# A change to a kernel

A Trainium2 kernel in raw Bass. Each change is traced through the code before it is run; then its result is given, and at the end why.

## The inputs

From the reference program:

~~~python
kernel_name = 'mk_gps_d1_gnn_r8_0906a6'
~~~

The reference program's inputs, by name, type and shape:

~~~text
x: float32 [12500, 256]
src: int32 [212500]
dst: int32 [212500]
L0_gnn_W1: float32 [256, 128]
L0_gnn_b1: float32 [128]
L0_gnn_W2: float32 [128, 256]
L0_gnn_b2: float32 [256]
L0_mix_W_qk: float32 [2, 256, 256]
L0_mix_b_qk: float32 [2, 256]
L0_mix_W_v: float32 [256, 256]
L0_mix_b_v: float32 [256]
L0_mix_gamma: float32 [256]
L0_mix_beta: float32 [256]
L0_ffn_attention_mask: float32 [8, 1, 1, 512]
L0_ffn_wr: float32 [256, 1]
L0_ffn_br: float32 [1]
L0_ffn_w1: float32 [256, 1024]
L0_ffn_b1: float32 [1024]
L0_ffn_w2: float32 [1024, 256]
L0_ffn_b2: float32 [256]
~~~

## The kernel

This version passes the check below. Parts that the changes do not touch are left out, as marked.

~~~python
import concourse.bass as bass
from concourse import mybir
from contextlib import ExitStack
import math
def gps_layer_kernel(nc, x, src, dst, W1, b1, W2, b2, W_qk, b_qk, W_v, b_v, gamma, beta, attention_mask, wr, br,
                     w1, fb1, w2, fb2, out):
    f32, bf16, i32, i16 = mybir.dt.float32, mybir.dt.bfloat16, mybir.dt.int32, mybir.dt.int16
    ALU, ACT, AX = mybir.AluOpType, mybir.ActivationFunctionType, mybir.AxisListType
    ds = bass.ds
    P = 128
    N, D = x.shape
    F = W1.shape[1]
    HID = w1.shape[1]
    E = src.shape[0]
    TILES = math.ceil(N / P)
    TWOS = TILES // 2
    LAST = N - (TILES - 1) * P
    KD, KH = D // P, HID // P
    HALF = 8
    PAIR = 2 * HALF
    PAIRS = 4 * math.ceil(math.ceil(E / (PAIR * P)) / 4)
# ... lines 22 to 32 left out
    CHUNKS = PAIRS * PAIR
# ... lines 34 to 41 left out
    LANES = UNIT * PAIR // LANE
    TABLE1_PARTS = [(g * GROUP, (g + 1) * GROUP) for g in range(GROUPS - 1)]
    TABLE1_PARTS += [(TILES - GROUP, TILES - GROUP // 2), (TILES - GROUP // 2, TILES)]
    CTL_TILE = 4 * ROW // F
    KSEL = max(1, int(0.5 * N)) - 1
    EPS = 1e-5
    assert D == KD * P and F == P and HID == KH * P and GROUPS * GROUP == TILES and PAIRS <= P
    assert DEG_GROUPS * UNITS * UNIT == PAIRS and 1 < DEG_GROUPS < GROUPS - 2
    assert LEAD < XT_BUFS and 4 * ROW + 26 * PAIRS <= F * TILES and UNITS <= GROUP and ALL_UNITS % 2 == 0 and UNITS + GROUP <= ALL_UNITS and SUB >= WIN
    assert 0 < EDGES_IN_LAST <= ROW and PAD_NODE >= N and 2 * TWOS == TILES and 2 < TWOS
    assert HALF < LAST_CHUNKS and PAIRS % 2 == 0 and TILES // 2 + 1 < PAIRS // 2 - 1
    ctx = ExitStack()
    with ctx:
        def sb(name, shape, dt=f32):
            return ctx.enter_context(nc.sbuf_tensor(name, shape, dt))
        def sem(name):
            return ctx.enter_context(nc.semaphore(name))
        table = [nc.dram_tensor(f"table{i}", [TILES * P, F], f32).ap() for i in range(2)]
        base_rows = nc.dram_tensor("base_rows", [TILES * P, D], f32).ap()
        xs = sb("xs", [P, TILES, D])
        acc = sb("acc", [P, TILES + 1, F])
        indices = sb("indices", [P, CHUNKS + 2 * SETS * PAIR])
        src_idx = indices[:, 0:CHUNKS // 2].bitcast(i16)
        dst_of = indices[:, CHUNKS // 2:CHUNKS].bitcast(i16)
        idx_now = indices[:, CHUNKS:CHUNKS + 2 * SETS * PAIR].bitcast(i32).rearrange("p (a c) -> p a c", a=2)
        folded = sb("folded", [P, KD * F + (KD + 3) * D + 2 * P])
# ... lines 68 to 73 left out
        gW1 = folded[:, 0:KD * F].rearrange("p (k f) -> p k f", k=KD)
        Pmix, rest = folded[:, KD * F:KD * (F + D)].rearrange("p (k d) -> p k d", k=KD), KD * (F + D)
        gW2, crow, wrrow = (folded[:, rest + i * D:rest + (i + 1) * D] for i in range(3))
        from_base, below_base = (folded[:, rest + 3 * D + i * P:rest + 3 * D + (i + 1) * P] for i in range(2))
        b1row = sb("b1row", [P, F])
# ... lines 79 to 83 left out
        base_col = sb("base_col", [P, 2 * PAIRS])
        sm = sb("sm", [P, 64])
        ARENA = 12160
        arena = sb("arena", [P, ARENA])
        at = [0]
        def carve(*dims, dt=f32, start=None):
            if start is not None:
                at[0] = start
            n = math.prod(dims)
            words = n if dt not in (bf16, i16) else n // 2
            v = arena[:, at[0]:at[0] + words]
            at[0] += words
            assert at[0] <= ARENA, at[0]
            if dt != f32:
                v = v.bitcast(dt)
            names = " ".join("abcd"[:len(dims)])
            sizes = {"abcd"[i]: dims[i] for i in range(len(dims))}
            return v if len(dims) == 1 else v.rearrange(f"p ({names}) -> p {names}", **sizes)
        oh_r = carve(OH_BUFS, LANES, SUB * LANE, dt=bf16, start=0)
        oh_q = carve(OH_BUFS, LANES, WIN * LANE, dt=bf16)
        wide_r = carve(2, HALF, SUB, dt=bf16, start=0)
        wide_q = carve(2, HALF, SUBS * TILES, dt=bf16)
# ... lines 106 to 114 left out
        ones_row = carve(P)[0:1, :]
        mean_of = carve(P)
        statsA = carve(GROUP, 6)
        mean2, ssq, dif = carve(GROUP), carve(GROUP), carve(GROUP)
        iota_n = carve(P)
# ... lines 120 to 131 stand in the diff
        En = carve(2, KD, P)
        behind_En = at[0]
        GT = carve(KD, D, start=of_keys)
        lam = carve(KD, D)
# ... lines 136 to 143 stand in the diff
        x1 = carve(D)
        ln = carve(D)
        base = carve(D)
        aggs = carve(F)
        H = carve(KH, P)
# ... lines 149 to 162 left out
        before = carve(TILES)
        selw = carve(TILES)
        zer = carve(TILES)
        selection_end = at[0]
        assert selection_end <= PAIR * F and PAIRS % 2 == 0
# ... lines 168 to 174 left out
        acc_slots = TILES * F // (HG * D)
        arena_slots = (ARENA - selection_end) // (HG * D)
        SLOTS = acc_slots + 2 + arena_slots
        assert SLOTS == STEPS and indices.shape[1] == HG * D and folded.shape[1] == HG * D
# ... lines 179 to 182 left out
        in_arena = arena[:, ARENA - arena_slots * HG * D:ARENA].rearrange("p (s j d) -> p s j d", s=arena_slots, j=HG)
# ... lines 184 to 187 left out
        rrow = accf[0:1, 4 * ROW:4 * ROW + 26 * PAIRS].rearrange("p (r n) -> p r n", r=13)
        low_row = rrow[:, 5, PAIRS:PAIRS + ALL_UNITS]
        low_of = carve(ALL_UNITS, start=ARENA - PAIRS)
        steps32 = carve(SUBS * TILES, start=ARENA - PAIRS - SUBS * TILES)
        stats = sb("stats", [P, 6])
# ... lines 193 to 200 stand in the diff
        both = wts
        ramp2 = bank[7][:, 0:2 * P]
        def h1_slot(n):
            return bank[XT_BUFS + n % H1_SLOTS][:, 0:F]
        s_tail_zero = sem("x_tail_zeroed")
# ... lines 206 to 243 left out
        s_gath = [[sem(f"gathered{h}_{k}") for k in range(HALF // 2)] for h in range(4)]
        s_S = [[sem(f"S_ready{i}_{h}") for h in range(2)] for i in range(2)]
        s_sum = [[sem(f"visit_summed{i}_{h}") for h in range(2)] for i in range(2)]
        s_fl = [[sem(f"visit_added{i}_{h}") for h in range(2)] for i in range(2)]
        s_xb = [sem(f"extra_base_ready{i}") for i in range(2)]
        s_xS = [sem(f"extra_S_ready{i}") for i in range(2)]
        s_xsum = [sem(f"extra_visit_summed{i}") for i in range(2)]
        s_xfl = [sem(f"extra_visit_added{i}") for i in range(2)]
# ... lines 252 to 260 left out
        s_mE = sem("mix_exps_ready")
        s_mET = sem("mix_exps_transposed")
        s_mEe = sem("mix_exps_evacuated")
        s_mG = sem("mix_sums_ready")
# ... lines 265 to 270 stand in the diff
        s_aggs = sem("agg_scaled")
        s_dxn = sem("ff_xn_ready")
        s_dT = sem("ff_first_transposed")
        s_dTe = sem("ff_first_evacuated")
# ... lines 275 to 302 left out
        def bc(ap, shape):
            return ap.broadcast_to(shape)
        own_table = "the kernel's own control table holds no other"
        def within(eng, value, least, most):
            return eng.snap(nc.s_assert_within(value, least, most, skip_runtime_bounds_check_because=own_table))
        def control_words(engine_type, g, first, n):
            _, words = nc.values_load_multi_w_load_instructions(
                ctl[0:1, ds(g, 1), first:first + n].rearrange("p a c -> p (a c)"), engines=[engine_type], min_val=0,
                max_val=(1 << 31) - 1, skip_runtime_bounds_check_because=own_table)
            return words
        def places(eng, word):
            return [(within(eng, (word >> (16 * h + 7)) & (P - 1), 0, TILES - 1),
                     within(eng, (word >> (16 * h)) & (P - 1), 0, P - 1)) for h in range(2)]
        def next_turns(eng, word):
            return [within(eng, (word >> (16 + 8 * h)) & (P - 1), 0, P - 1) for h in range(2)]
        def stage(eng, word, k):
            rel = eng.snap(word >> (8 * k))
            return within(eng, rel & 0x7F, 0, TILES - 1), eng.snap((rel >> 7) & 1)
        def extra_steps(eng, engine_type, g, word):
            begin = nc.values_load(ctl[0:1, ds(g, 1), 3:4].rearrange("p a c -> p (a c)"), engines=[engine_type],
                                   min_val=0, max_val=2 * (TILES + 1) * PAIRS)
            begin = eng.snap(begin)
            windows = [within(eng, (word >> (8 * h)) & 0xFF, 1, TILES) for h in range(2)]
            return [(begin, windows[0]), (eng.snap(begin + windows[0] + 1), windows[1])]
        @block.sync
        def _(sp):
# ... lines 329 to 346 left out
            sp.dma_start(xs[0:LAST, TILES - 1, :], x[(TILES - 1) * P:N, :]).then_inc(s_xtail, 16)
# ... lines 348 to 362 left out
            with sp.Fori(0, TILES) as t:
                sp.wait_ge(s_fin, t + 1)
                sp.dma_start(table_t[1][:, ds(t, 1), :], acc[:, ds(t, 1), :]).then_inc(s_tab2, 16)
# ... lines 366 to 369 left out
            with sp.Fori(0, TILES) as t:
                sp.wait_ge(s_base, t + 1)
                sp.dma_start(base_t[:, ds(t, 1), :], base.rearrange("p (a d) -> p a d", a=1)).then_inc(s_basew, 16)
# ... lines 373 to 400 left out
        def _(pool):
# ... lines 402 to 408 left out
            pool.iota(iota_n, [[1, P]], base=0, channel_multiplier=0,
# ... lines 410 to 413 left out
            pool.affine_select(out=from_base[:, :], in_=from_base[:, :], compare_op=ALU.is_ge, fill=0.0, base=1 - P,
                               pattern=[[1, P]], channel_multiplier=1).then_inc(s_masks, 1)
            pool.affine_select(out=below_base[:, :], in_=below_base[:, :], compare_op=ALU.is_ge, fill=0.0, base=P - 2,
                               pattern=[[-1, P]], channel_multiplier=-1).then_inc(s_masks, 1)
            pool.iota(steps32, [[1, SUBS * TILES]], base=0, channel_multiplier=0,
                      allow_small_or_imprecise_dtypes=True).then_inc(s_const, 1)
            pool.iota(lanes32, [[1, SUB], [0, LANE]], base=0, channel_multiplier=0,
# ... lines 421 to 423 left out
            pool.tensor_scalar(q_by_lane, lanes32[:, 0:WIN * LANE], float(SUB), None, ALU.mult).then_inc(s_const, 1)
# ... lines 425 to 428 left out
            def next_indices(gg):
                pool.tensor_copy(idx_now[:, gg % 2, :], src_idx[:, gg * SETS * PAIR:(gg + 1) * SETS * PAIR])\
                    .then_inc(s_idx, 1)
            def gather_layer(layer):
                for gg in range(sets):
                    pool.wait_ge(s_idx, layer * sets + gg + 1)
                    for i in range(SETS):
                        for h in range(2):
                            pool.wait_ge(s_sum[layer][h], gg * SETS + i + 1)
                            quarter = 2 * (i % 2) + h
                            real = HALF if gg * SETS + i < PAIRS - 1 else min(HALF, LAST_CHUNKS - h * HALF)
                            for k in range(real):
                                c = i * PAIR + h * HALF + k
                                pool.indirect_dma_start(
                                    ring[:, quarter * HALF + k, :], None, table[layer],
                                    bass.IndirectOffsetOnAxis(ap=idx_now[:, gg % 2, c:c + 1], axis=0),
                                ).then_inc(s_gath[quarter][k // 2], 16)
                        if i == 1 and gg + 1 < sets:
                            next_indices(gg + 1)
            pool.wait_ge(s_eTe, 2 * (PAIR // 4))
# ... lines 449 to 455 left out
        def _(act):
            act.dma_start(gW1[:, :, :], W1.rearrange("(k p) f -> p k f", p=P)).then_inc(s_w1, 16)
            for e in range(2):
                for b in range(PAIR // 4):
                    i = e * (PAIR // 4) + b
                    act.wait_ge(s_eT, i + 1)
                    view = bank[i % 2][:, 0:4 * PAIRS].rearrange("p (c g) -> p g c", g=PAIRS)
                    to = (dst_of if e == 0 else src_idx)[:, 0:CHUNKS].rearrange("p (g c) -> p g c", c=PAIR)
                    act.activation(to[:, :, 4 * b:4 * b + 4], view, ACT.Copy).then_inc(s_eTe, 1)
            def evacuate_x(n):
# ... lines 466 to 468 left out
                act.activation(xTA[:, n % XT_BUFS, :], bank[n % XT_BUFS][:, 0:D], ACT.Copy).then_inc(s_TAe, 1)
# ... lines 470 to 489 left out
                if n >= behind:
                    evacuate_h1(n - behind)
                    if (n - behind) % GROUP == GROUP // 3 and (n - behind) // GROUP + 1 < GROUPS:
                        deviations((n - behind) // GROUP + 1)
# ... lines 494 to 500 stand in the diff
                act.wait_ge(s_mG, t + 1)
                for j in range(2):
                    tile = 2 * t + j if isinstance(t, int) else act.snap(t * 2 + j)
                    last = act.activation(xn[:, j, :], xs[:, ds(tile, 1), :].rearrange("p a d -> p (a d)"), ACT.Identity,
                                          bias=nmr[:, ds(tile, 1)], scale=rstd[:, ds(tile, 1)])
                last.then_inc(s_mxn, 1)
                act.wait_ge(s_mT, t + 1)
                act.activation(xT.rearrange("p k n -> p (k n)"), pT[:, :], ACT.Copy).then_inc(s_mTe, 1)
                act.wait_ge(s_mb, t + 1)
                act.activation(sm[:, 22:24], sm[:, 20:22], ACT.Exp)
                for k in range(KD):
                    last = act.activation(ET[:, k, 0:n], pK[:, 2 * k * P:2 * k * P + n], ACT.Exp, bias=sm[:, 24 + k:25 + k],
                                          accum_out=sm[:, 26 + k:27 + k])
                last.then_inc(s_mE, 1)
                act.wait_ge(s_mET, t + 1)
                act.activation(En.rearrange("p j k n -> p (j k n)"), pE[:, :], ACT.Copy).then_inc(s_mEe, 1)
# ... lines 517 to 522 stand in the diff
            act.wait_ge(s_m3, 2)
            act.activation(sm[:, 34:36], sm[:, 32:34], ACT.Sqrt, bias=epscol[:, 0:1]).then_inc(s_m2, 1)
            act.wait_ge(s_m1, 4)
            act.activation(Pmix[:, :, :].rearrange("p k d -> p (k d)"), pG[:, :], ACT.Copy).then_inc(s_m2, 1)
            act.wait_ge(s_mixed, 1)
            def ff_xn(t):
                act.activation(xnD, xs[:, ds(t, 1), :].rearrange("p a d -> p (a d)"), ACT.Identity,
                               bias=nmr[:, ds(t, 1)], scale=rstd[:, ds(t, 1)]).then_inc(s_dxn, 1)
            def ff_of_tile(t, following):
                act.wait_ge(s_dT, t + 1)
                act.activation(T3.rearrange("p k n -> p (k n)"), pT[:, 0:3 * P], ACT.Copy).then_inc(s_dTe, 1)
# ... lines 534 to 538 left out
                act.activation(T3[:, 0:KD, :].rearrange("p k n -> p (k n)"), pT[:, 0:D], ACT.Copy).then_inc(s_lTe, 1)
# ... lines 540 to 546 left out
            with act.Fori(0, TILES - 1) as t:
                ff_of_tile(t, act.snap(t + 1))
# ... lines 549 to 558 left out
        def _(pe):
            pe.wait_ge(s_const, 5)
            pe.wait_ge(s_w1, 16)
            for k in range(KD):
                last = nc.tensor.matmul(bank[4][:, 0:F], mean_of, gW1[:, k, :], start=(k == 0), stop=(k == KD - 1))
            last.then_inc(s_mean, 1)
            def transpose_edges(e):
                pe.wait_ge((s_rowsf, s_srcf)[e], 1)
                rows = (dst_rows, src_rows)[e]
                for b in range(PAIR // 4):
                    i = e * (PAIR // 4) + b
                    if i >= 2:
                        pe.wait_ge(s_eTe, i - 1)
                    for c in range(4):
                        k = 4 * b + c
                        last = nc.tensor.transpose(bank[i % 2][:, c * PAIRS:(c + 1) * PAIRS],
# ... lines 575 to 578 left out
            for i in range(4):
                last = nc.tensor.transpose(bank[6][0:1, i * P:i * P + PAIRS], rng[0:PAIRS, i:i + 1],
# ... lines 581 to 583 left out
            nc.tensor.matmul(bank[6][:, 0:ALL_UNITS], ones_row, low_row, start=True, stop=True)\
              .then_inc(s_low, 1)
            nc.tensor.matmul(bank[6][:, P:P + 2 * PAIRS], ones_row, rrow[:, 12, :], start=True, stop=True)\
              .then_inc(s_low, 1)
            transpose_edges(1)
            pe.wait_ge(s_eTe, 2 * (PAIR // 4))
            pe.wait_ge(s_w1c, 1)
            def transposes_a(n):
# ... lines 592 to 597 left out
                for k in range(KD):
                    last = nc.tensor.transpose(bank[n % XT_BUFS][:, k * P:(k + 1) * P], xs[:, n, k * P:(k + 1) * P],
# ... lines 600 to 609 left out
            def first_columns(g):
                first = g * UNITS // 2
                n = ((g + 1) * UNITS - 1) // 2 - first + 1
                _, words = nc.values_load_multi_w_load_instructions(
                    cols_row[0:1, first:first + n], engines=[mybir.EngineType.PE], min_val=0, max_val=(1 << 31) - 1)
                cols = []
                for w in words:
                    w = pe.snap(w)
                    for col in (w & 0xFFF, w >> 12):
                        cols.append(pe.snap(nc.s_assert_within(
                            pe.snap(col), 0, SUBS * TILES - 1,
                            skip_runtime_bounds_check_because="the kernel's own table of columns holds no other")))
                return cols[g * UNITS % 2:]
            def degrees_of_unit(u, col):
                pe.wait_ge(s_oh, u + 1)
                window = pDeg[0:SUB, ds(col, WIN)]
                for c in range(UNIT * PAIR):
# ... lines 627 to 630 left out
            def degrees_in_full(gg, first, last_gg):
                for par in range(2):
                    pe.wait_ge(s_oh, gg * 2 + par + 1)
                    for c in range(HALF):
                        last = nc.tensor.matmul(pDeg[0:SUB, 0:SUBS * TILES], wide_r[:, par, c, :], wide_q[:, par, c, :],
                                                start=(first and par == 0 and c == 0),
                                                stop=(last_gg and par == 1 and c == HALF - 1))
# ... lines 638 to 648 left out
            with pe.Else():
                degrees_in_full(0, True, False)
                with pe.Fori(1, PAIRS - 1) as gg:
# ... lines 652 to 657 left out
                    transposes_a(n)
                if n >= LEAD:
                    h1_a(n - LEAD)
            def held(value):
                return value if isinstance(value, int) else pe.snap(value)
# ... lines 663 to 669 stand in the diff
                        before[k]()
                    if k >= chunks:
                        continue
# ... lines 673 to 691 stand in the diff
                pe.wait_ge(s_mxn, t + 1)
                for j in range(2):
                    for k in range(KD):
                        last = nc.tensor.transpose(pT[:, (2 * k + j) * P:(2 * k + j + 1) * P],
                                                   xn[:, j, k * P:(k + 1) * P], ident[:, :])
                last.then_inc(s_mT, 1)
            def mix_keys(t, e):
                if e == 0:
                    pe.wait_ge(s_mTe, t + 1)
                for k in range(KD):
                    last = nc.tensor.matmul(pK[:, 2 * e * P:2 * (e + 1) * P], Wk[:, k, e * P:(e + 1) * P], xT[:, k, :],
# ... lines 703 to 705 left out
            def mix_2(t):
                pe.wait_ge(s_mE, t + 1)
                for j in range(2):
                    for k in range(KD):
                        last = nc.tensor.transpose(pE[:, (j * KD + k) * P:(j * KD + k + 1) * P],
                                                   ET[:, k, j * P:(j + 1) * P], ident[:, :])
                last.then_inc(s_mET, 1)
            def mix_3(t):
                pe.wait_ge(s_mEe, t + 1)
                for k in range(KD):
                    for j in range(2):
                        last = nc.tensor.matmul(pG[:, k * D:(k + 1) * D], En[:, j, k, :], xn[:, j, :],
                                                start=(j == 0), stop=(j == 1))
# ... lines 719 to 725 stand in the diff
                gg1 = held(gg * 32 + 32)
                g1 = held(g + 1)
                _, extra = control_words(mybir.EngineType.PE, g, 1, 2)
                extra_visits(0, gg1, g, par, extra, last_pair)
                if mixing and par == 0:
                    visit(0, gg1, g1, 2 * par, {6: lambda: mix_1(gg)})
                    visit(0, gg1, g1, 2 * par + 1, {4: lambda: mix_keys(gg, 0), 6: lambda: mix_keys(gg, 1)})
                elif mixing:
                    visit(0, gg1, g1, 2 * par, {6: lambda: mix_2(gg)})
                    visit(0, gg1, g1, 2 * par + 1, {4: lambda: mix_3(gg)})
                else:
                    visit(0, gg1, g1, 2 * par, {}, last_pair)
                    visit(0, gg1, g1, 2 * par + 1, {}, last_pair)
            with pe.Fori(0, TILES // 2) as gg:
                for par in range(2):
                    pair_of_layer_1(gg, par, True)
            pe.wait_ge(s_m3, 1)
            for c in range(KD):
                for k in range(KD):
# ... lines 745 to 750 stand in the diff
                                               ident[:, :])
            last.then_inc(s_m1, 1)
            pe.wait_ge(s_m2, 1)
            for c in range(KD):
                for k in range(KD):
                    last = nc.tensor.matmul(pE[:, c * D:(c + 1) * D], GT[:, k, c * P:(c + 1) * P], Wv[:, k, :],
                                            start=(k == 0), stop=(k == KD - 1))
            last.then_inc(s_m1, 1)
            for par in range(2):
                pair_of_layer_1(TILES // 2, par, False)
            pe.wait_ge(s_m3, 3)
            for k in range(KD):
                for c in range(KD):
                    last = nc.tensor.matmul(pG[:, k * D:(k + 1) * D], WqT[:, c, k * P:(k + 1) * P], lam[:, c, :],
                                            start=(c == 0), stop=(c == KD - 1))
            last.then_inc(s_m1, 1)
            for c in range(KD):
                last = nc.tensor.matmul(pT[:, 0:D], bqb[:, c, :], lam[:, c, :], start=(c == 0), stop=(c == KD - 1))
            last.then_inc(s_m1, 1)
            with pe.Fori(TILES // 2 + 1, PAIRS // 2 - 1) as gg:
                for par in range(2):
                    pair_of_layer_1(gg, par, False)
            for par in range(2):
                pair_of_layer_1(PAIRS // 2 - 1, par, False, last_pair=(par == 1))
            pe.wait_ge(s_mixed, 1)
            pe.wait_ge(s_fw, 32)
            def ff_1(t):
                pe.wait_ge(s_dxn, t + 1)
                pe.wait_ge(s_aggs, t + 1)
                nc.tensor.transpose(pT[:, 0:P], aggs, ident[:, :])
                for k in range(KD):
                    last = nc.tensor.transpose(pT[:, (k + 1) * P:(k + 2) * P], xnD[:, k * P:(k + 1) * P], ident[:, :])
# ... lines 783 to 790 left out
            def ff_2(t):
                pe.wait_ge(s_ln, t + 1)
                for k in range(KD):
                    last = nc.tensor.transpose(pT[:, k * P:(k + 1) * P], ln[:, k * P:(k + 1) * P], ident[:, :])
# ... lines 795 to 818 left out
            def pair_of_layer_2(gg, par, last_pair=False):
                g = gg * 2 + par
                gg1 = held(gg * 32 + (32 + 32 * (PAIRS // 2)))
                g1 = held(g + 1)
                flags, extra = control_words(mybir.EngineType.PE, g, 1, 2)
                (t0, f0), (t1, f1) = (stage(pe, flags, k) for k in range(2))
                extra_visits(1, gg1, g, par, extra, last_pair)
                visit(1, gg1, g1, 2 * par,
                      {1: lambda: of_tile(f1, ff_3, t1, 0), 4: lambda: of_tile(f1, ff_3, t1, 1),
                       6: lambda: of_tile(f0, ff_1, t0)}, last_pair)
                visit(1, gg1, g1, 2 * par + 1,
                      {0: lambda: of_tile(f0, ff_mixed, t0), 4: lambda: of_tile(f0, ff_2, t0),
                       6: lambda: of_tile(f0, ff_hidden, t0, 0)}, last_pair)
                of_tile(f0, ff_hidden, t0, 1)
            with pe.Fori(0, PAIRS // 2 - 1) as gg:
                for par in range(2):
# ... lines 835 to 837 left out
            flags, = control_words(mybir.EngineType.PE, PAIRS, 1, 1)
# ... lines 839 to 855 left out
            for i in range(1 + len(ROUNDS)):
                pe.wait_ge(s_part, i + 1)
                nc.tensor.matmul(bank[2][:, 0:CAND], ones_m, part, start=True, stop=True).then_inc(s_cnt, 1)
# ... lines 859 to 865 left out
            nc.tensor.matmul(bank[4][:, 0:1], ones_m, sm[:, 51:52], start=True, stop=True).then_inc(s_cnt, 1)
        @block.vector
        def _(dve):
# ... lines 869 to 883 left out
            dve.wait_ge(s_eTe, PAIR // 4)
# ... lines 885 to 902 left out
            def scales_of_group(g):
# ... lines 904 to 907 left out
                dve.tensor_tensor(both[:, gs], rstd[:, gs], dinv[:, gs], ALU.mult).then_inc(s_both, 1)
# ... lines 909 to 966 left out
            def in_full(gg, first):
                for par in range(2):
                    if not first:
                        dve.wait_ge(s_ohu, gg * 2 + par - 1)
                    one_hots(((wide_r[:, par], r16, SUB), (wide_q[:, par], q32, SUBS * TILES)),
                             ds(gg * PAIR + par * HALF, HALF), HALF)
            def control_table():
# ... lines 974 to 997 left out
                link(dve.scalar_tensor_tensor(tmp_r, flag_r, 128.0, rel_r, ALU.mult, ALU.add))
                link(dve.scalar_tensor_tensor(done_w, tmp_r[:, 0:PAIRS + 1], 256.0, tmp_r[:, 1:PAIRS + 2], ALU.mult,
# ... lines 1000 to 1012 left out
                link(dve.scalar_tensor_tensor(both_r, cnt2[:, :, 1], 256.0, cnt2[:, :, 0], ALU.mult, ALU.add))
                link(dve.tensor_tensor(both_r, both_r, some_r, ALU.mult))
                link(dve.tensor_copy(words(2, PAIRS), both_r))
                link(dve.tensor_tensor(steps_r, cnt2[:, :, 0], cnt2[:, :, 1], ALU.add))
                link(dve.scalar_tensor_tensor(steps_r, steps_r, 2.0, some_r, ALU.add, ALU.mult))
# ... lines 1018 to 1027 left out
            with dve.Else():
                steps[0] = links_before
                dve.tensor_scalar(q32, q32, 1.0 / SUB, None, ALU.mult).then_inc(s_bn, 1)
                dve.wait_ge(s_bn, 1)
                in_full(0, True)
                with dve.Fori(1, PAIRS) as gg:
# ... lines 1034 to 1051 left out
            dve.memset(sm[:, 16:18], -3.0e38)
            dve.memset(sm[:, 18:20], 0.0)
            link(dve.memset(Gs, 0.0))
            dve.wait_ge(s_small, 16 * 11)
            dve.wait_ge(s_tab1, 16 * len(TABLE1_PARTS))
# ... lines 1057 to 1078 stand in the diff
                        base = sm[:, 61:62]
                        dve.tensor_copy(base, base_col[:, ds(g * 2 + h, 1)]).then_inc(s_xb[layer], 1)
# ... lines 1081 to 1102 stand in the diff
                dve.scalar_tensor_tensor(a, a, di, b1row[:, :], ALU.mult, ALU.add).then_inc(s_fin0, 1)
                dve.wait_ge(s_fin0, t + 1)
                dve.tensor_scalar(a, a, 0.0, di, ALU.max, ALU.mult).then_inc(s_fin, 1)
            def mix_1(t, n):
                k = [0]
# ... lines 1108 to 1112 left out
                step(dve.tensor_reduce(sm[:, 28:30], pK[:, :].rearrange("p (k n) -> p k n", k=KD)[:, :, 0:n], AX.X,
# ... lines 1114 to 1120 left out
            def mix_3(t):
                dve.wait_ge(s_mE, t + 1)
                dve.tensor_tensor(sm[:, 18:20], sm[:, 18:20], sm[:, 22:24], ALU.mult).then_inc(s_mch2, 1)
                dve.wait_ge(s_mch2, t + 1)
                dve.tensor_tensor(sm[:, 18:20], sm[:, 18:20], sm[:, 26:28], ALU.add)
                dve.wait_ge(s_mG, t + 2)
                for k in range(KD):
# ... lines 1128 to 1171 stand in the diff
                link(dve.bn_stats(stats2[:, c, :], lam[:, c, :]))
                link(dve.bn_aggr(mv[:, :], stats2[:, c, :]))
# ... lines 1174 to 1181 stand in the diff
            link(dve.tensor_tensor(sm[:, 36:38], sm[:, 36:38], sm[:, 34:36], ALU.mult))
            link(dve.tensor_tensor(sm[:, 36:38], sm[:, 10:12], sm[:, 36:38], ALU.subtract))
            for c in range(KD):
# ... lines 1185 to 1202 stand in the diff
            class Chain:
                PER = 7
                def __init__(self, k=0):
                    self.k = k
                def step(self, t, ins):
                    self.k += 1
                    assert self.k <= Chain.PER
                    ins.then_inc(s_dch, 1)
                    dve.wait_ge(s_dch, t * Chain.PER + self.k)
            def ff_1(t, ch):
                ch.step(t, dve.tensor_scalar(aggs, acc[:, ds(t, 1), :].rearrange("p a f -> p (a f)"), dinv[:, ds(t, 1)],
                                             None, ALU.mult))
                dve.sem_inc(s_aggs, 1)
                ch.step(t, dve.tensor_tensor(x1, xs[:, ds(t, 1), :].rearrange("p a f -> p (a f)"), crow[:, :],
                                             ALU.add))
                dve.sem_inc(s_passed, 1)
            def ff_norm(t, ch):
# ... lines 1220 to 1226 left out
                dve.tensor_scalar(ln, x1, mv[:, 0:1], sm[:, 41:42], ALU.subtract, ALU.mult).then_inc(s_ln, 1)
            def ff_route(t, ch):
                dve.wait_ge(s_ln, t + 1)
                dve.wait_ge(s_basew, t * 16 + 16)
                dve.tensor_tensor(base, x1, ln, ALU.add).then_inc(s_base, 1)
                dve.wait_ge(s_base, t + 1)
                ch.step(t, dve.tensor_tensor_reduce(out=x1, in0=ln, in1=wrrow[:, :], scale=1.0, scalar=0.0,
                                                    op0=ALU.mult, op1=ALU.add, accum_out=sm[:, 42:43]))
                ch.step(t, dve.tensor_tensor(sm[:, 43:44], sm[:, 42:43], brcol[:, :], ALU.add))
                dve.tensor_copy(wts[:, ds(t, 1)], sm[:, 43:44])
                assert ch.k == Chain.PER
            def ff_3(t):
                rows = xs[:, ds(t, 1), :].rearrange("p a f -> p (a f)")
# ... lines 1240 to 1242 left out
                dve.tensor_scalar(rows, rows, sm[:, 43:44], None, ALU.mult).then_inc(s_wd, 1)
            def ff_route_and_3(t):
                ff_route(t, Chain(Chain.PER - 2))
                ff_3(t)
            def pair_of_layer_2(g, last=False):
                g1, g3 = (g + 1, g + 3) if isinstance(g, int) else (dve.snap(g + 1), dve.snap(g + 3))
                now, flags, extra = control_words(mybir.EngineType.DVE, g, 0, 3)
# ... lines 1250 to 1272 stand in the diff
                for i, (b, n) in enumerate(ROUNDS):
                    for c in range((1 << n) - 1):
                        dve.memset(steps_of[:, i, c:c + 1].bitcast(i32), (c + 1) << b)
                link(dve.memset(zer, 0.0))
                link(dve.tensor_tensor_scan(lower, ident[:, :], bc(zer[:, 0:1], [P, P]), 0.0, ALU.add, ALU.add))
                link(dve.tensor_tensor(lower, lower, ident[:, :], ALU.subtract))
                link(dve.tensor_scalar(sm[:, 57:58], lower[:, LAST:LAST + 1], 1.0, 3.0e38, ALU.subtract, ALU.mult))
            pair_of_layer_2(0)
            with dve.Fori(1, PAIRS - 1) as g:
# ... lines 1282 to 1284 left out
            flags, = control_words(mybir.EngineType.DVE, PAIRS, 1, 1)
            (tend, _), (t1, f1) = (stage(dve, flags, k) for k in range(2))
            dve.wait_ge(s_fl[1][1], PAIRS)
            with dve.If(f1 > 0):
                ff_route_and_3(t1)
            def leftover(t, before):
                ch = Chain()
                ff_1(t, ch)
                if before is not None:
                    ff_3(before)
# ... lines 1295 to 1297 left out
            with dve.If(tend + 1 < TILES):
                with dve.Fori(tend + 1, TILES) as t:
# ... lines 1300 to 1303 left out
            link(dve.tensor_tensor(wts[:, TILES - 1:TILES], wts[:, TILES - 1:TILES], lower[:, LAST:LAST + 1], ALU.mult))
# ... lines 1305 to 1308 left out
            link(dve.tensor_scalar(sm[:, 55:56], bank[2][:, 0:1], float(KSEL), None, ALU.is_ge))
            link(dve.tensor_scalar(sm[:, 58:59], sm[:, 55:56], 2.0, -1.0, ALU.mult, ALU.add))
            link(dve.tensor_scalar(sm[:, 56:57], sm[:, 55:56], float(KSEL - (N - KSEL + 1)), float(N - KSEL + 1),
                                   ALU.mult, ALU.add))
            link(dve.tensor_scalar(ws, wts[:, :], sm[:, 58:59], None, ALU.mult))
            link(dve.tensor_tensor(ws[:, TILES - 1:TILES], ws[:, TILES - 1:TILES], lower[:, LAST:LAST + 1], ALU.mult))
            link(dve.tensor_tensor(ws[:, TILES - 1:TILES], ws[:, TILES - 1:TILES], sm[:, 57:58], ALU.add))
            for i, (b, n) in enumerate(ROUNDS):
                m = (1 << n) - 1
                link(dve.tensor_tensor(cand_i[:, 0:m], steps_of[:, i, 0:m].bitcast(i32), bc(key_i, [P, m]),
# ... lines 1319 to 1326 left out
                link(dve.tensor_scalar(cand[:, 0:m], bank[2][:, 0:m], sm[:, 56:57], 0.0, ALU.is_ge, ALU.add,
                                       accum_out=rb))
                link(dve.tensor_scalar(add_i, rb, float(1 << b), None, ALU.mult))
                link(dve.tensor_tensor(key_i, key_i, add_i, ALU.bitwise_or))
            link(dve.tensor_scalar(key, key, sm[:, 58:59], None, ALU.mult))
# ... lines 1332 to 1337 left out
            link(dve.tensor_copy(colsum, bank[2][:, 0:TILES]))
            link(dve.tensor_tensor_scan(before, colsum, zer, 0.0, ALU.add, ALU.add))
            link(dve.tensor_tensor(before, before, colsum, ALU.subtract))
            link(dve.tensor_tensor(before, before, bank[3][:, 0:TILES], ALU.add))
            link(dve.tensor_scalar(sm[:, 59:60], bank[4][:, 0:1], -1.0, float(KSEL), ALU.mult, ALU.add))
            link(dve.scalar_tensor_tensor(selw, before, sm[:, 59:60], eq, ALU.is_lt, ALU.mult))
# ... lines 1344 to 1346 left out
            def selected_rows(i):
                for j in range(ON_DVE):
                    t = i * HG + j
                    last = dve.scalar_tensor_tensor(slots[i][:, j, :], xs[:, t, :], selw[:, t:t + 1],
                                                    slots[i][:, j, :], ALU.mult, ALU.add)
# ... lines 1352 to 1385 left out
~~~

## The check

Each version is built for the chip and then run in the instruction-level simulator with its race detector on. The run must end, and the outputs must be finite and agree with the reference within bounds. A version can fail by a data race, a semaphore race, a deadlock, NaN or inf, wrong values, a read of memory that it has not written, or a refusal by the build. The simulator fills memory that was never written with NaN and refuses most reads of bytes that still belong to an earlier tile.

## Change 1, to the kernel above

~~~diff
--- before.py
+++ after.py
@@ -120,12 +120,13 @@
         lanes32 = carve(SUB * LANE)
         assert at[0] <= ARENA - PAIRS - SUBS * TILES
         ring = carve(2 * PAIR, F, start=0)
-        S = carve(2, HALF, P)
+        S_even = carve(2, HALF, P)
         after_S = at[0]
-        Wk = carve(KD, D)
+        S_odd = carve(2, HALF, P, start=ARENA - 2 * HALF * P)
+        Wk = carve(KD, D, start=after_S)
         Wv = carve(KD, D)
-        Wq = carve(KD, D)
         xn = carve(2, D)
+        Wq = xn
         of_keys = at[0]
         xT = carve(KD, 2 * P)
         ET = carve(KD, 2 * P)
@@ -136,8 +137,11 @@
         WqT = carve(KD, D)
         assert at[0] == behind_En
         Gs = carve(KD, D)
+        bqb = Gs[:, 0, :].rearrange("p (k n) -> p k n", k=KD)
         bvrow = carve(D)
-        bqb = carve(KD, P)
+        assert at[0] <= ARENA - 2 * HALF * P
+        def S_of(layer, par, h):
+            return (S_odd if layer == 0 and par == 1 else S_even)[:, h]
         fw1 = carve(KD, HID, start=after_S)
         fw2 = carve(KH, D)
         xnD = gW1[:, :, :].rearrange("p k f -> p (k f)")
@@ -193,8 +197,9 @@
         stats2 = sb("stats2", [P, 2, 6])
         mv = sb("mv", [P, 2])
         bank = [ctx.enter_context(nc.psum_tensor(f"bank{i}", [P, 512], f32)) for i in range(8)]
-        visit_sum = [bank[0], bank[1]]
-        pT, pK, pE, pG = bank[2], bank[3], bank[4], bank[5]
+        def visit_sum(layer, par, h):
+            return bank[(4, 6)[h] if layer == 0 and par == 1 else h][:, 0:F]
+        pT, pK, pE, pG = bank[2], bank[3], bank[2], bank[5]
         pY1, pY = bank[3], bank[4]
         pH = [bank[5], bank[6]]
         pDeg = bank[7]
@@ -265,6 +270,7 @@
         s_mu = sem("mix_sums_added")
         s_mch2 = sem("mix_sum_chain")
         s_mz = sem("mix_weights_loaded")
+        s_wq = sem("query_weights_loaded")
         s_m1, s_m2, s_m3 = sem("lambda_pe"), sem("lambda_evacuated"), sem("lambda_dve")
         s_mixed = sem("mixer_folded")
         s_fw = sem("ff_weights_loaded")
@@ -494,7 +500,6 @@
             act.wait_ge(s_small, 16 * 11)
             act.wait_ge(s_tab1, 16 * len(TABLE1_PARTS))
             act.dma_start(Wk, W_qk[1].rearrange("(k p) e -> p k e", p=P)).then_inc(s_mz, 16)
-            act.dma_start(Wq, W_qk[0].rearrange("(k p) e -> p k e", p=P)).then_inc(s_mz, 16)
             act.dma_start(Wv, W_v.rearrange("(k p) e -> p k e", p=P)).then_inc(s_mz, 16)
             act.dma_start(bvrow, row(b_v)).then_inc(s_mz, 16)
             def mix(t, n):
@@ -517,6 +522,8 @@
             with act.Fori(0, TWOS - 1) as t:
                 mix(t, 2 * P)
             mix(TWOS - 1, P + LAST)
+            act.wait_ge(s_mG, TWOS + 1)
+            act.dma_start(Wq, W_qk[0].rearrange("(k p) e -> p k e", p=P)).then_inc(s_wq, 16)
             for i, (dsts, srcs) in enumerate(((GT, pT), (WqT, pK))):
                 act.wait_ge(s_m1, i + 1)
                 act.activation(dsts.rearrange("p k d -> p (k d)"), srcs[:, :], ACT.Copy).then_inc(s_m2, 1)
@@ -663,7 +670,8 @@
             def missing(quarter, k):
                 of_last = quarter * HALF - PAIR + k
                 return sum(c >= LAST_CHUNKS for c in (of_last, of_last + 1))
-            def sum_half(layer, h, quarter, gg1, before, last_pair):
+            def sum_half(layer, quarter, gg1, before, last_pair):
+                par, h = quarter // 2, quarter % 2
                 chunks = min(HALF, LAST_CHUNKS - h * HALF) if last_pair else HALF
                 for k in range(HALF):
                     if k in before:
@@ -673,19 +681,19 @@
                     if k % 2 == 0:
                         less = 16 * missing(quarter, k) * (layer + last_pair)
                         pe.wait_ge(s_gath[quarter][k // 2], held(gg1 - less) if less else gg1)
-                    last = nc.tensor.matmul(visit_sum[h][:, 0:F], S[:, h, k, :], ring[:, quarter * HALF + k, :],
+                    last = nc.tensor.matmul(visit_sum(layer, par, h), S_of(layer, par, h)[:, k, :], ring[:, quarter * HALF + k, :],
                                             start=(k == 0), stop=(k == chunks - 1))
                 return last
             def visit(layer, gg1, g1, quarter, before, last_pair=False):
                 h = quarter % 2
                 pe.wait_ge(s_S[layer][h], g1)
-                sum_half(layer, h, quarter, gg1, before, last_pair).then_inc(s_sum[layer][h], 1)
+                sum_half(layer, quarter, gg1, before, last_pair).then_inc(s_sum[layer][h], 1)
             def extra_visits(layer, gg1, g, par, word, last_pair=False):
                 with pe.If(word > 0):
                     for h, (begin, windows) in enumerate(extra_steps(pe, mybir.EngineType.PE, g, word)):
                         with pe.Fori(0, windows) as i:
                             pe.wait_ge(s_xS[layer], begin + i + 1)
-                            sum_half(layer, h, 2 * par + h, gg1, {}, last_pair).then_inc(s_xsum[layer], 1)
+                            sum_half(layer, 2 * par + h, gg1, {}, last_pair).then_inc(s_xsum[layer], 1)
                         pe.wait_ge(s_xS[layer], begin + windows + 1)
                         pe.sem_inc(s_xsum[layer], 1)
             def mix_1(t):
@@ -719,7 +727,7 @@
                 last.then_inc(s_mG, 1)
             pe.wait_ge(s_ctl, 1)
             pe.wait_ge(s_small, 16 * 11)
-            pe.wait_ge(s_mz, 16 * 4)
+            pe.wait_ge(s_mz, 16 * 3)
             pe.sem_inc(s_mG, 1)
             def pair_of_layer_1(gg, par, mixing, last_pair=False):
                 g = gg * 2 + par
@@ -745,6 +753,7 @@
                     last = nc.tensor.transpose(pT[:, k * D + c * P:k * D + (c + 1) * P], Gs[:, c, k * P:(k + 1) * P],
                                                ident[:, :])
             last.then_inc(s_m1, 1)
+            pe.wait_ge(s_wq, 16)
             for c in range(KD):
                 for k in range(KD):
                     last = nc.tensor.transpose(pK[:, c * D + k * P:c * D + (k + 1) * P], Wq[:, k, c * P:(c + 1) * P],
@@ -1057,22 +1066,22 @@
             for layer in range(2):
                 for h in range(2):
                     dve.sem_inc(s_sum[layer][h], 2)
-            def build(g, h, turn, base):
+            def build(layer, par, g, h, turn, base):
                 return dve.scalar_tensor_tensor(
-                    S[:, h], bc(dst_of[:, ds(g * PAIR + h * HALF, HALF)].rearrange("p (c a) -> p c a", a=1), [P, HALF, P]),
+                    S_of(layer, par, h), bc(dst_of[:, ds(g * PAIR + h * HALF, HALF)].rearrange("p (c a) -> p c a", a=1), [P, HALF, P]),
                     base, bc(ramp2[:, ds(turn, P)].rearrange("p (a n) -> p a n", a=1), [P, HALF, P]),
                     ALU.subtract, ALU.is_equal)
-            def build_main(layer, g, h, turn):
-                build(g, h, turn, base_col[:, ds(g * 2 + h, 1)]).then_inc(s_S[layer][h], 1)
-            def add(h, t, turn):
+            def build_main(layer, par, g, h, turn):
+                build(layer, par, g, h, turn, base_col[:, ds(g * 2 + h, 1)]).then_inc(s_S[layer][h], 1)
+            def add(layer, par, h, t, turn):
                 for k, mask in enumerate((from_base, below_base)):
                     a = acc[:, ds(t + k, 1), :].rearrange("p a f -> p (a f)")
-                    last = dve.scalar_tensor_tensor(a, visit_sum[h][:, 0:F], mask[:, ds(turn, 1)], a, ALU.mult, ALU.add)
+                    last = dve.scalar_tensor_tensor(a, visit_sum(layer, par, h), mask[:, ds(turn, 1)], a, ALU.mult, ALU.add)
                 return last
-            def add_main(layer, h, place, g3):
+            def add_main(layer, par, h, place, g3):
                 dve.wait_ge(s_sum[layer][h], g3)
-                add(h, *place).then_inc(s_fl[layer][h], 1)
-            def extra_visits(layer, g, at_places, word):
+                add(layer, par, h, *place).then_inc(s_fl[layer][h], 1)
+            def extra_visits(layer, par, g, at_places, word):
                 with dve.If(word > 0):
                     for h, (begin, windows) in enumerate(extra_steps(dve, mybir.EngineType.DVE, g, word)):
                         tile, turn = at_places[h]
@@ -1081,22 +1090,22 @@
                         dve.wait_ge(s_xb[layer], begin + 1)
                         dve.sem_inc(s_passed, 1)
                         with dve.Fori(0, windows) as i:
-                            build(g, h, turn, base).then_inc(s_xS[layer], 1)
+                            build(layer, par, g, h, turn, base).then_inc(s_xS[layer], 1)
                             dve.wait_ge(s_xsum[layer], begin + i + 1)
                             here = nc.s_assert_within(
                                 tile + i, 0, TILES - 1,
                                 skip_runtime_bounds_check_because="a window begins at or below a node of the graph")
-                            add(h, here, turn).then_inc(s_xfl[layer], 1)
+                            add(layer, par, h, here, turn).then_inc(s_xfl[layer], 1)
                             dve.wait_ge(s_xfl[layer], begin + i + 1)
                             dve.tensor_scalar(base, base, float(P), None, ALU.add).then_inc(s_xb[layer], 1)
                             dve.wait_ge(s_xb[layer], begin + i + 2)
                             dve.sem_inc(s_passed, 1)
-                        dve.memset(S[:, h], 0.0).then_inc(s_xS[layer], 1)
+                        dve.memset(S_of(layer, par, h), 0.0).then_inc(s_xS[layer], 1)
                         dve.sem_inc(s_xfl[layer], 1)
-            def first_builds(layer):
-                now, = control_words(mybir.EngineType.DVE, 0, 0, 1)
+            def builds_of_pair(layer, g):
+                now, = control_words(mybir.EngineType.DVE, g, 0, 1)
                 for h, (_, turn) in enumerate(places(dve, now)):
-                    build_main(layer, 0, h, turn)
+                    build_main(layer, g % 2, g, h, turn)
             def finish_layer_1(t):
                 a = acc[:, ds(t, 1), :].rearrange("p a f -> p (a f)")
                 di = dinv[:, ds(t, 1)]
@@ -1128,44 +1137,48 @@
                     last = dve.scalar_tensor_tensor(Gs[:, k, :], Gs[:, k, :], sm[:, 22 + k:23 + k],
                                                     pG[:, k * D:(k + 1) * D], ALU.mult, ALU.add)
                 last.then_inc(s_mu, 1)
-            def pair_of_layer_1(g, two, n, before, last=False):
-                g1, g3 = (g + 1, g + 3) if isinstance(g, int) else (dve.snap(g + 1), dve.snap(g + 3))
+            def pair_of_layer_1(g, par, two, n, before, last=False):
+                g1, g2, g3 = (g + 1, g + 2, g + 3) if isinstance(g, int) else [dve.snap(g + i) for i in (1, 2, 3)]
                 now, flags, extra = control_words(mybir.EngineType.DVE, g, 0, 3)
-                at_places, turns = places(dve, now), next_turns(dve, flags)
+                at_places = places(dve, now)
+                if not last:
+                    later, = control_words(mybir.EngineType.DVE, g2, 0, 1)
+                    turns = [turn for _, turn in places(dve, later)]
                 t0, f0 = stage(dve, flags, 0)
-                extra_visits(0, g, at_places, extra)
+                extra_visits(0, par, g, at_places, extra)
                 with dve.If(f0 > 0):
                     finish_layer_1(t0)
                 if before is not None:
                     mix_3(before)
-                add_main(0, 0, at_places[0], g3)
+                add_main(0, par, 0, at_places[0], g3)
                 if not last:
-                    build_main(0, g1, 0, turns[0])
+                    build_main(0, par, g2, 0, turns[0])
                 if n is not None:
                     mix_1(two, n)
                 dve.wait_ge(s_fl[0][0], g1)
-                add_main(0, 1, at_places[1], g3)
+                add_main(0, par, 1, at_places[1], g3)
                 if not last:
                     dve.wait_ge(s_fl[0][1], g1)
-                    build_main(0, g1, 1, turns[1])
-            first_builds(0)
-            pair_of_layer_1(0, 0, 2 * P, None)
-            pair_of_layer_1(1, None, None, None)
+                    build_main(0, par, g2, 1, turns[1])
+            builds_of_pair(0, 0)
+            builds_of_pair(0, 1)
+            pair_of_layer_1(0, 0, 0, 2 * P, None)
+            pair_of_layer_1(1, 1, None, None, None)
             with dve.Fori(1, TWOS - 1) as two:
-                pair_of_layer_1(dve.snap(two * 2), two, 2 * P, two - 1)
-                pair_of_layer_1(dve.snap(two * 2 + 1), None, None, None)
+                pair_of_layer_1(dve.snap(two * 2), 0, two, 2 * P, two - 1)
+                pair_of_layer_1(dve.snap(two * 2 + 1), 1, None, None, None)
             mix_3(TWOS - 2)
             dve.memset(ET[:, :, P + LAST:2 * P], 0.0)
-            pair_of_layer_1(TILES - 2, TWOS - 1, P + LAST, None)
-            pair_of_layer_1(TILES - 1, None, None, None)
+            pair_of_layer_1(TILES - 2, 0, TWOS - 1, P + LAST, None)
+            pair_of_layer_1(TILES - 1, 1, None, None, None)
             mix_3(TWOS - 1)
             dve.wait_ge(s_mu, TWOS)
             link(dve.reciprocal(sm[:, 18:20], sm[:, 18:20]))
             for c in range(KD):
                 last = dve.tensor_scalar(Gs[:, c, :], Gs[:, c, :], sm[:, 18 + c:19 + c], None, ALU.mult)
             last.then_inc(s_m3, 1)
+            dve.wait_ge(s_m1, 3)
             dve.tensor_copy(bqb, bc(sm[:, 12:14].rearrange("p (k a) -> p k a", a=1), [P, KD, P]))
-            dve.wait_ge(s_m1, 3)
             link(dve.tensor_tensor(lam, pE[:, :].rearrange("p (c d) -> p c d", c=KD),
                                    bc(bvrow.rearrange("p (a d) -> p a d", a=1), [P, KD, D]), ALU.add))
             for c in range(KD):
@@ -1174,8 +1187,7 @@
                 dve.tensor_copy(sm[:, 36 + c:37 + c], mv[:, 0:1])
                 link(dve.tensor_copy(sm[:, 32 + c:33 + c], mv[:, 1:2]))
             dve.sem_inc(s_m3, 1)
-            with dve.Fori(TILES, TILES + 1) as g:
-                pair_of_layer_1(g, None, None, None)
+            pair_of_layer_1(TILES, 0, None, None, None)
             dve.wait_ge(s_m2, 3)
             link(dve.reciprocal(sm[:, 34:36], sm[:, 34:36]))
             link(dve.tensor_tensor(sm[:, 34:36], sm[:, 34:36], sm[:, 8:10], ALU.mult))
@@ -1185,18 +1197,19 @@
                 last = dve.tensor_scalar(lam[:, c, :], lam[:, c, :], sm[:, 34 + c:35 + c], sm[:, 36 + c:37 + c],
                                          ALU.mult, ALU.add)
             last.then_inc(s_m3, 1)
-            with dve.Fori(TILES + 1, TILES + 2) as g:
-                pair_of_layer_1(g, None, None, None)
+            pair_of_layer_1(TILES + 1, 1, None, None, None)
             dve.wait_ge(s_m1, 5)
             dve.wait_ge(s_m2, 4)
             dve.tensor_tensor(crow[:, :], crow[:, :], pT[:, 0:D], ALU.add).then_inc(s_mixed, 1)
-            with dve.Fori(TILES + 2, PAIRS - 1) as g:
-                pair_of_layer_1(g, None, None, None)
-            pair_of_layer_1(PAIRS - 1, None, None, None, last=True)
+            with dve.Fori((TILES + 2) // 2, PAIRS // 2 - 1) as two:
+                for par in range(2):
+                    pair_of_layer_1(dve.snap(two * 2 + par), par, None, None, None)
+            for g in range(PAIRS - 2, PAIRS):
+                pair_of_layer_1(g, g % 2, None, None, None, last=True)
             flags, = control_words(mybir.EngineType.DVE, PAIRS, 1, 1)
             tend, _ = stage(dve, flags, 0)
             dve.wait_ge(s_fl[0][1], PAIRS)
-            first_builds(1)
+            builds_of_pair(1, 0)
             with dve.Fori(tend, TILES) as t:
                 finish_layer_1(t)
             dve.wait_ge(s_tab2, 16 * TILES)
@@ -1250,23 +1263,23 @@
                 at_places, turns = places(dve, now), next_turns(dve, flags)
                 (t0, f0), (t1, f1) = (stage(dve, flags, k) for k in range(2))
                 ch = Chain()
-                extra_visits(1, g, at_places, extra)
+                extra_visits(1, 0, g, at_places, extra)
                 with dve.If(f1 > 0):
                     ff_route(t1, Chain(Chain.PER - 2))
                 with dve.If(f0 > 0):
                     ff_1(t0, ch)
-                add_main(1, 0, at_places[0], g3)
+                add_main(1, 0, 0, at_places[0], g3)
                 if not last:
-                    build_main(1, g1, 0, turns[0])
+                    build_main(1, 0, g1, 0, turns[0])
                 with dve.If(f1 > 0):
                     ff_3(t1)
                 with dve.If(f0 > 0):
                     ff_norm(t0, ch)
                 dve.wait_ge(s_fl[1][0], g1)
-                add_main(1, 1, at_places[1], g3)
+                add_main(1, 0, 1, at_places[1], g3)
                 if not last:
                     dve.wait_ge(s_fl[1][1], g1)
-                    build_main(1, g1, 1, turns[1])
+                    build_main(1, 0, g1, 1, turns[1])
             def prepare_selection():
                 dve.memset(ones_m, 1.0)
                 dve.memset(part, 0.0)
~~~

### Trace

1. The diff, hunk by hunk.
- Carves: `S_even` after `ring`, `S_odd` at `ARENA - 2048`; `Wq = xn`; `bqb` becomes a view of `Gs[:, 0]`; new helper `S_of`.
- PSUM: `visit_sum(layer, par, h)` uses banks 4 and 6 for layer 0, par 1; `pE` moves from bank 4 to bank 2, which is also `pT`.
- New `s_wq`. The `Wq` DMA moves behind `s_mG`, and the `s_mz` count on PE falls from 4 to 3.
- PE: `sum_half`, `visit` and `extra_visits` take the new S and banks. PE waits on `s_wq` before the Wq transposes.
- DVE: `build`, `add` and their callers take `par`. `builds_of_pair` replaces `first_builds`.
- DVE layer 1: builds run two pairs ahead, `pair_of_layer_1` takes `par`, loops are regrouped, and `last=True` now covers PAIRS-2 and PAIRS-1.
- DVE mixer: the `bqb` copy moves behind `s_m1` 3. Layer 2 passes par 0.

2. Arena space, in words. `ring` 32*128 = 4096. `S_even` 2048 gives 6144. The bridge assert `at[0] == behind_En` and the shape of `pT` (512 columns for KD*2P) give KD = 2, D = 256. `Wk` reaches 6656, `Wv` 7168, `xn` 7680, `xT` 8192, `ET` 8704, `En` 9216. From 7680, `GT`, `lam`, `WqT` also end at 9216. `Gs` reaches 9728 and `bvrow` 9984. `S_odd` starts at 12160-2048 = 10112, so 128 words remain and the new assert holds.

3. Does `S_odd` destroy setup data? `low_of` and `steps32` lie at the top of the arena. Their printed uses belong to setup, and the builds come after the waits on `s_small` and `s_tab1`. Some of their readers are left out, so nothing is charged here.

4. Does `Wq = xn` race? PE reads `xn` in `mix_3`, which ends with `s_mG`. One `pe.sem_inc(s_mG, 1)` plus TWOS mixes makes TWOS+1, exactly what ACT awaits before its DMA. ACT's own writes of `xn` precede that through `s_mxn`. PE reads `Wq` after `s_wq` 16. `s_mz` now has three DMAs, 48, and PE asks 48. Closed.

5. Can `pT` and `pE` collide in bank 2? In a mix, `mix_2` writes `pE` after `s_mE`, which ACT issues after its `s_mTe` copy of `pT`. The next `mix_1` writes `pT` after `s_mxn`, which stands behind `s_mG`, hence behind `s_mEe`, the read of `pE`. In the fold, PE writes `pE` after `s_m2` 1, the `GT` copy out of `pT`. The last write to `pT[:, 0:D]` follows `s_m3` 3, after DVE has read `pE` into `lam`. Ordered.

6. `bqb` inside `Gs`: PE's transposes of `Gs` signal `s_m1` 1, and the copy waits for 3. PE reads `bqb` after `s_m3` 3. Size KD*P = 256 = D. Sound.

7. Counts of the two-ahead builds. `s_sum` starts at 2. `builds_of_pair` for 0 and 1 brings `s_S[0][h]` to 2. At g = 0, PE waits 1, sums into bank 0 and gives `s_sum` 3; DVE waits g3 = 3, adds, and builds pair 2, `s_S` = 3. At g = 1, PE waits 2 and uses banks 4 and 6; DVE waits 4 and builds pair 3. PE at g = 2 waits 3, which exists only after the build behind pair 0's add. At g = PAIRS-3, g2 = PAIRS-1 and `s_S` reaches PAIRS. PE's last pair asks PAIRS. No deadlock, and each S half is rewritten only after its sum.

8. Bank 4 or 6 against layer 2's `pY` and `pH`: PE's `ff_1` waits on `s_aggs`, raised by DVE after layer 1's last adds, and the later stages follow it. Fine.

9. What orders successive adds on `acc`? `add` does `scalar_tensor_tensor(a, visit_sum..., mask, a, ...)`, reading and writing `acc[:, t+k]`. Inside a pair, h = 1 stands behind `dve.wait_ge(s_fl[0][0], g1)`. Between pairs there is the wait
`if not last: dve.wait_ge(s_fl[0][1], g1)`.
At g = 0, a middle g and PAIRS-3 it runs. Formerly only PAIRS-1 skipped it, and `dve.wait_ge(s_fl[0][1], PAIRS)` followed. Now `for g in range(PAIRS - 2, PAIRS)` passes `last=True` to both, so pair PAIRS-2 issues its h = 1 add and leaves with no wait on `s_fl[0][1]` PAIRS-1.

10. Does something else cover it? Pair PAIRS-1 loads control words, may do extra visits, may call `finish_layer_1(t0)`, then waits `s_sum[0][0]` >= PAIRS+2. That sum needs `s_S[0][0]` = PAIRS, from the build issued during PAIRS-3, before the h = 1 add of PAIRS-2. PE's next sum therefore says nothing about that add. `s_gath` depends on the pool, whose waits are on sums, not on adds. The register loads and branches are sequencer work. With no extra word and no finish, no DVE completion is awaited in between.

11. Do the addresses meet? The accumulators are two-tile windows following the destinations of consecutive edge groups. Half 1 of PAIRS-2 and half 0 of PAIRS-1 are neighbours, and `HALF < LAST_CHUNKS` puts real edges in the last pair, so sharing a tile is expected. If `f0 > 0`, `finish_layer_1` instead reads `acc[:, t0]` first; a tile that the window has just left was probably touched by that same add. The control-table lines setting this lag are left out. The Trainium skill's Vector engine page states that the DRAIN does not make a same-engine read-after-write safe without a semaphore.

12. Weighing. Space, banks 2, 4 and 6, `Wq`, `bqb` and the semaphore totals hold. The lost `s_fl[0][1]` wait after pair PAIRS-2 leaves a read-modify-write of `acc` unordered against the previous write. The hazard lies in the program order itself, and only a later finish or an extra visit could hide it. The expected first failure is a race report on `acc`.

Verdict before the run: it fails with a data race (chance of passing: 13 in 100).

### Result

The version failed with a data race.

~~~text
RaceCondition: Single-core race (core 0)
READ(acc) without proper synchronization with prior op WRITE(acc) which is DVE instruction #1652, but this READ is only synchronized with DVE instructions through #1651.
Prior Instruction I-20667 : DVE TensorScalarPtr out=[dt.float32@acc_set:R[DVE_tmp_20665][[12672, 128], [1, 128]]] in=[dt.float32@bank1_set:[[512, 128], [1, 128]], dt.float32@folded_set:R[DVE_tmp_20676][[1792, 128], [1, 1]], dt.float32@acc_set:R[DVE_tmp_20665][[12672, 128], [1, 128]]] op0=AluOpType.mult reverse0=False op1=AluOpType.add reverse1=False apply_transpose=False is_tensor_scalar_addr=False is_scalar_tensor_tensor=True is_tensor_tensor_scan=False negate_second_output=False 
Current Instruction I-20896 : DVE TensorScalarPtr out=[dt.float32@acc_set:R[DVE_tmp_20894][[12672, 128], [1, 128]]] in=[dt.float32@bank4_set:[[512, 128], [1, 128]], dt.float32@folded_set:R[DVE_tmp_20903][[1792, 128], [1, 1]], dt.float32@acc_set:R[DVE_tmp_20894][[12672, 128], [1, 128]]] op0=AluOpType.mult reverse0=False op1=AluOpType.add reverse1=False apply_transpose=False is_tensor_scalar_addr=False is_scalar_tensor_tensor=True is_tensor_tensor_scan=False negate_second_output=False 
~~~

## Trying a fix

Step 9 found it: I-20667 reads bank1, the par 0, h = 1 add of pair PAIRS-2; I-20896 reads bank4, pair PAIRS-1's h = 0 add. Ordering reaches #1651, the write is #1652. The `s_fl[0][1]` wait must run when `last` is true, without the build.

~~~diff
--- before.py
+++ after.py
@@ -1158,6 +1158,6 @@
                 dve.wait_ge(s_fl[0][0], g1)
                 add_main(0, par, 1, at_places[1], g3)
+                dve.wait_ge(s_fl[0][1], g1)
                 if not last:
-                    dve.wait_ge(s_fl[0][1], g1)
                     build_main(0, par, g2, 1, turns[1])
             builds_of_pair(0, 0)
~~~

Every layer-1 pair now ends by awaiting its own h = 1 add, so the next add, extra visit or finish on `acc` is ordered. At PAIRS-2 the wait asks PAIRS-1, which that add supplies; at PAIRS-1 it repeats the existing wait for PAIRS. No count or space changes. The risk is a second fault in layer 2, which the stopped run did not show; the printed bank and arena handovers look ordered, so a pass is likely. Chance of passing: 85 in 100.

The patched version passed the check.

The run confirms that awaiting `s_fl[0][1]` after each layer-1 pair removes the race and that no fault hidden behind it fails the check; the patched version was not run on a chip. The patch cures the fault. It gives up only the overlap of PAIRS-2's h = 1 add with what follows. At PAIRS-1 the wait repeats the printed wait for PAIRS. Layer 2 needed no such mend for the run to pass; which of its pairs pass `last=True` stands in left-out lines.

## Why change 1 failed

A wait placed for one operation can also order another. Before the change only PAIRS-1 skipped the wait under `if not last:`, and the wait for PAIRS after the loop protected what followed; PAIRS-2 still took it.

The rule comes from the report: program order on one engine did not count as synchronization. The Trainium skill's VectorE page also says that one intervening DVE op removed the staleness, and the add's second instruction may be one, so harm on a chip is unclear.

The trace in hindsight. Steps 9 and 10 decided it, and both hold. Step 3 rested on left-out readers of the setup data, and step 11 on left-out control-table lines and on an expected sharing of a tile. The report settles that the checker saw an overlap in `acc`. The patched version, which moves only this wait, passes with `S_odd`, `Wq = xn`, `bqb` and the shared bank 2 as the change made them, which settles those doubts in the simulator.

To carry over. When a software pipeline is deepened so that a `last` flag covers more iterations, list each wait under that flag and check whether it also orders a later access to the same bytes, as `s_fl[0][1]` did for `acc`.
